# Moving the residual subtraction of the staged embeddings to GpSimd, interleaving the next chunk's gathers with it, and rescheduling the transposes

A Trainium2 kernel in raw Bass, reviewed for correctness before it was run.

## The reference

~~~python
import numpy as np
import jax
import jax.numpy as jnp
def _softmax(x, axis=-1):
    return jax.nn.softmax(x, axis=axis)
def _gelu(x):
    return jax.nn.gelu(x, approximate=True)
def _silu(x):
    return jax.nn.silu(x)
def _sigmoid(x):
    return jax.nn.sigmoid(x)
def _layernorm(x, axis=-1, eps=1e-05):
    m = jnp.mean(x, axis=axis, keepdims=True)
    v = jnp.var(x, axis=axis, keepdims=True)
    return (x - m) / jnp.sqrt(v + eps)
def _scatter_add(tgt, idx, src, axis=0):
    return tgt.at[idx].add(src)
def _segment_sum(src, seg, n):
    return jax.ops.segment_sum(src, seg, n)
kernel_name = 'mk_dlrm_tower_d1_rec_r8_158832'
def setup_inputs(seed: int=0):
    np.random.seed(seed)
    _w = jnp.asarray
    def _rec_inputs():
        import jax
        import jax.numpy as jnp
        _tk = jax.random.key(seed)
        dense_ctx = jax.random.normal(jax.random.fold_in(_tk, 190), (2048, 16), jnp.float32)
        ids = jnp.stack([jax.random.randint(jax.random.fold_in(_tk, 200 + f), (2048,), 0, v, jnp.int32) for f, v in enumerate([125000, 1000, 12500, 1000, 125000, 1250, 125000, 1250, 1000, 1000, 1000, 1000, 1000, 1000, 1000, 1250, 1250, 12500, 1000, 1000, 1250, 1000, 1000, 1250, 12500, 12500, 12500, 1250, 1000, 1000, 12500, 1250, 12500, 1250, 1250, 1250, 1250, 1250, 1250, 1250])], axis=1)
        tbl_0 = 0.05 * jax.random.normal(jax.random.fold_in(_tk, 500 + 0), (125000, 64), jnp.float32)
        tbl_1 = 0.05 * jax.random.normal(jax.random.fold_in(_tk, 500 + 1), (1000, 64), jnp.float32)
        tbl_2 = 0.05 * jax.random.normal(jax.random.fold_in(_tk, 500 + 2), (12500, 64), jnp.float32)
        tbl_3 = 0.05 * jax.random.normal(jax.random.fold_in(_tk, 500 + 3), (1000, 64), jnp.float32)
        tbl_4 = 0.05 * jax.random.normal(jax.random.fold_in(_tk, 500 + 4), (125000, 64), jnp.float32)
        tbl_5 = 0.05 * jax.random.normal(jax.random.fold_in(_tk, 500 + 5), (1250, 64), jnp.float32)
        tbl_6 = 0.05 * jax.random.normal(jax.random.fold_in(_tk, 500 + 6), (125000, 64), jnp.float32)
        tbl_7 = 0.05 * jax.random.normal(jax.random.fold_in(_tk, 500 + 7), (1250, 64), jnp.float32)
        tbl_8 = 0.05 * jax.random.normal(jax.random.fold_in(_tk, 500 + 8), (1000, 64), jnp.float32)
        tbl_9 = 0.05 * jax.random.normal(jax.random.fold_in(_tk, 500 + 9), (1000, 64), jnp.float32)
        tbl_10 = 0.05 * jax.random.normal(jax.random.fold_in(_tk, 500 + 10), (1000, 64), jnp.float32)
        tbl_11 = 0.05 * jax.random.normal(jax.random.fold_in(_tk, 500 + 11), (1000, 64), jnp.float32)
        tbl_12 = 0.05 * jax.random.normal(jax.random.fold_in(_tk, 500 + 12), (1000, 64), jnp.float32)
        tbl_13 = 0.05 * jax.random.normal(jax.random.fold_in(_tk, 500 + 13), (1000, 64), jnp.float32)
        tbl_14 = 0.05 * jax.random.normal(jax.random.fold_in(_tk, 500 + 14), (1000, 64), jnp.float32)
        tbl_15 = 0.05 * jax.random.normal(jax.random.fold_in(_tk, 500 + 15), (1250, 64), jnp.float32)
        tbl_16 = 0.05 * jax.random.normal(jax.random.fold_in(_tk, 500 + 16), (1250, 64), jnp.float32)
        tbl_17 = 0.05 * jax.random.normal(jax.random.fold_in(_tk, 500 + 17), (12500, 64), jnp.float32)
        tbl_18 = 0.05 * jax.random.normal(jax.random.fold_in(_tk, 500 + 18), (1000, 64), jnp.float32)
        tbl_19 = 0.05 * jax.random.normal(jax.random.fold_in(_tk, 500 + 19), (1000, 64), jnp.float32)
        tbl_20 = 0.05 * jax.random.normal(jax.random.fold_in(_tk, 500 + 20), (1250, 64), jnp.float32)
        tbl_21 = 0.05 * jax.random.normal(jax.random.fold_in(_tk, 500 + 21), (1000, 64), jnp.float32)
        tbl_22 = 0.05 * jax.random.normal(jax.random.fold_in(_tk, 500 + 22), (1000, 64), jnp.float32)
        tbl_23 = 0.05 * jax.random.normal(jax.random.fold_in(_tk, 500 + 23), (1250, 64), jnp.float32)
        tbl_24 = 0.05 * jax.random.normal(jax.random.fold_in(_tk, 500 + 24), (12500, 64), jnp.float32)
        tbl_25 = 0.05 * jax.random.normal(jax.random.fold_in(_tk, 500 + 25), (12500, 64), jnp.float32)
        tbl_26 = 0.05 * jax.random.normal(jax.random.fold_in(_tk, 500 + 26), (12500, 64), jnp.float32)
        tbl_27 = 0.05 * jax.random.normal(jax.random.fold_in(_tk, 500 + 27), (1250, 64), jnp.float32)
        tbl_28 = 0.05 * jax.random.normal(jax.random.fold_in(_tk, 500 + 28), (1000, 64), jnp.float32)
        tbl_29 = 0.05 * jax.random.normal(jax.random.fold_in(_tk, 500 + 29), (1000, 64), jnp.float32)
        tbl_30 = 0.05 * jax.random.normal(jax.random.fold_in(_tk, 500 + 30), (12500, 64), jnp.float32)
        tbl_31 = 0.05 * jax.random.normal(jax.random.fold_in(_tk, 500 + 31), (1250, 64), jnp.float32)
        tbl_32 = 0.05 * jax.random.normal(jax.random.fold_in(_tk, 500 + 32), (12500, 64), jnp.float32)
        tbl_33 = 0.05 * jax.random.normal(jax.random.fold_in(_tk, 500 + 33), (1250, 64), jnp.float32)
        tbl_34 = 0.05 * jax.random.normal(jax.random.fold_in(_tk, 500 + 34), (1250, 64), jnp.float32)
        tbl_35 = 0.05 * jax.random.normal(jax.random.fold_in(_tk, 500 + 35), (1250, 64), jnp.float32)
        tbl_36 = 0.05 * jax.random.normal(jax.random.fold_in(_tk, 500 + 36), (1250, 64), jnp.float32)
        tbl_37 = 0.05 * jax.random.normal(jax.random.fold_in(_tk, 500 + 37), (1250, 64), jnp.float32)
        tbl_38 = 0.05 * jax.random.normal(jax.random.fold_in(_tk, 500 + 38), (1250, 64), jnp.float32)
        tbl_39 = 0.05 * jax.random.normal(jax.random.fold_in(_tk, 500 + 39), (1250, 64), jnp.float32)
        _rk = jax.random.fold_in(_tk, 7)
        W_top1 = 0.0354441 * jax.random.normal(jax.random.fold_in(_tk, 801), (796, 512), jnp.float32)
        W_top2 = 0.0441942 * jax.random.normal(jax.random.fold_in(_tk, 802), (512, 256), jnp.float32)
        W_top3 = 0.0625 * jax.random.normal(jax.random.fold_in(_tk, 803), (256, 1), jnp.float32)
        b_top1 = jnp.zeros((512,), jnp.float32)
        b_top2 = jnp.zeros((256,), jnp.float32)
        return (dense_ctx, ids, tbl_0, tbl_1, tbl_2, tbl_3, tbl_4, tbl_5, tbl_6, tbl_7, tbl_8, tbl_9, tbl_10, tbl_11, tbl_12, tbl_13, tbl_14, tbl_15, tbl_16, tbl_17, tbl_18, tbl_19, tbl_20, tbl_21, tbl_22, tbl_23, tbl_24, tbl_25, tbl_26, tbl_27, tbl_28, tbl_29, tbl_30, tbl_31, tbl_32, tbl_33, tbl_34, tbl_35, tbl_36, tbl_37, tbl_38, tbl_39, W_top1, b_top1, W_top2, b_top2, W_top3)
    dense_ctx, ids, tbl_0, tbl_1, tbl_2, tbl_3, tbl_4, tbl_5, tbl_6, tbl_7, tbl_8, tbl_9, tbl_10, tbl_11, tbl_12, tbl_13, tbl_14, tbl_15, tbl_16, tbl_17, tbl_18, tbl_19, tbl_20, tbl_21, tbl_22, tbl_23, tbl_24, tbl_25, tbl_26, tbl_27, tbl_28, tbl_29, tbl_30, tbl_31, tbl_32, tbl_33, tbl_34, tbl_35, tbl_36, tbl_37, tbl_38, tbl_39, W_top1, b_top1, W_top2, b_top2, W_top3 = _rec_inputs()
    def _L0_rec_setup():
        import jax, jax.numpy as jnp
        import numpy as np
        def _pair_indices(num_fields):
            i_idx, j_idx = np.triu_indices(num_fields, k=1)
            return (jnp.asarray(i_idx), jnp.asarray(j_idx))
        key = jax.random.key(seed)
        k1, k2 = jax.random.split(key)
        B, F, D = (256, 40, 64)
        P = F * (F - 1) // 2
        x = jax.random.normal(k1, (B, F, D), dtype=jnp.float32)
        W = jax.random.normal(k2, (P, D, D), dtype=jnp.float32) * (1.0 / np.sqrt(D))
        return {'x': x, 'W': W}
    _L0_rec_all = _L0_rec_setup()
    _L0_rec_in = {k: v for k, v in _L0_rec_all.items() if k in ('W',)}
    del _L0_rec_all
    return {'dense_ctx': dense_ctx, 'ids': ids, 'tbl_0': tbl_0, 'tbl_1': tbl_1, 'tbl_2': tbl_2, 'tbl_3': tbl_3, 'tbl_4': tbl_4, 'tbl_5': tbl_5, 'tbl_6': tbl_6, 'tbl_7': tbl_7, 'tbl_8': tbl_8, 'tbl_9': tbl_9, 'tbl_10': tbl_10, 'tbl_11': tbl_11, 'tbl_12': tbl_12, 'tbl_13': tbl_13, 'tbl_14': tbl_14, 'tbl_15': tbl_15, 'tbl_16': tbl_16, 'tbl_17': tbl_17, 'tbl_18': tbl_18, 'tbl_19': tbl_19, 'tbl_20': tbl_20, 'tbl_21': tbl_21, 'tbl_22': tbl_22, 'tbl_23': tbl_23, 'tbl_24': tbl_24, 'tbl_25': tbl_25, 'tbl_26': tbl_26, 'tbl_27': tbl_27, 'tbl_28': tbl_28, 'tbl_29': tbl_29, 'tbl_30': tbl_30, 'tbl_31': tbl_31, 'tbl_32': tbl_32, 'tbl_33': tbl_33, 'tbl_34': tbl_34, 'tbl_35': tbl_35, 'tbl_36': tbl_36, 'tbl_37': tbl_37, 'tbl_38': tbl_38, 'tbl_39': tbl_39, 'W_top1': W_top1, 'b_top1': b_top1, 'W_top2': W_top2, 'b_top2': b_top2, 'W_top3': W_top3, 'L0_rec_W': _L0_rec_in['W']}
def reference(dense_ctx, ids, tbl_0, tbl_1, tbl_2, tbl_3, tbl_4, tbl_5, tbl_6, tbl_7, tbl_8, tbl_9, tbl_10, tbl_11, tbl_12, tbl_13, tbl_14, tbl_15, tbl_16, tbl_17, tbl_18, tbl_19, tbl_20, tbl_21, tbl_22, tbl_23, tbl_24, tbl_25, tbl_26, tbl_27, tbl_28, tbl_29, tbl_30, tbl_31, tbl_32, tbl_33, tbl_34, tbl_35, tbl_36, tbl_37, tbl_38, tbl_39, W_top1, b_top1, W_top2, b_top2, W_top3, L0_rec_W):
    import jax
    import jax.numpy as jnp
    def _L0_rec_ref(x, W):
        import jax, jax.numpy as jnp
        import numpy as np
        def _pair_indices(num_fields):
            i_idx, j_idx = np.triu_indices(num_fields, k=1)
            return (jnp.asarray(i_idx), jnp.asarray(j_idx))
        B, F, D = x.shape
        i_idx, j_idx = _pair_indices(F)
        vi = x[:, i_idx, :]
        vj = x[:, j_idx, :]
        viW = jnp.einsum('bpd,pde->bpe', vi, W)
        out = jnp.einsum('bpe,bpe->bp', viW, vj)
        return out
    e = jnp.stack([tbl_0[ids[:, 0]], tbl_1[ids[:, 1]], tbl_2[ids[:, 2]], tbl_3[ids[:, 3]], tbl_4[ids[:, 4]], tbl_5[ids[:, 5]], tbl_6[ids[:, 6]], tbl_7[ids[:, 7]], tbl_8[ids[:, 8]], tbl_9[ids[:, 9]], tbl_10[ids[:, 10]], tbl_11[ids[:, 11]], tbl_12[ids[:, 12]], tbl_13[ids[:, 13]], tbl_14[ids[:, 14]], tbl_15[ids[:, 15]], tbl_16[ids[:, 16]], tbl_17[ids[:, 17]], tbl_18[ids[:, 18]], tbl_19[ids[:, 19]], tbl_20[ids[:, 20]], tbl_21[ids[:, 21]], tbl_22[ids[:, 22]], tbl_23[ids[:, 23]], tbl_24[ids[:, 24]], tbl_25[ids[:, 25]], tbl_26[ids[:, 26]], tbl_27[ids[:, 27]], tbl_28[ids[:, 28]], tbl_29[ids[:, 29]], tbl_30[ids[:, 30]], tbl_31[ids[:, 31]], tbl_32[ids[:, 32]], tbl_33[ids[:, 33]], tbl_34[ids[:, 34]], tbl_35[ids[:, 35]], tbl_36[ids[:, 36]], tbl_37[ids[:, 37]], tbl_38[ids[:, 38]], tbl_39[ids[:, 39]]], axis=1)
    z = _L0_rec_ref(e, L0_rec_W)
    z = z.reshape(z.shape[0], -1)
    h = jnp.concatenate([z, dense_ctx], axis=1)
    h = jnp.maximum(h @ W_top1 + b_top1, 0.0)
    h = jnp.maximum(h @ W_top2 + b_top2, 0.0)
    y = h @ W_top3
    return y
_drawn_inputs = setup_inputs
def setup_inputs(seed=0):
    import zlib
    import numpy as np
    out = dict(_drawn_inputs(seed))
    spreads = {'b_top1': (0.0, 0.1), 'b_top2': (0.0, 0.1)}
    factors = {}
    for name, (base, spread) in spreads.items():
        noise = np.random.default_rng([zlib.crc32(name.encode()), seed]).standard_normal(out[name].shape)
        drawn = base * np.exp(spread * noise) if base else spread * noise
        out[name] = jnp.asarray(drawn.astype(out[name].dtype))
    for name, factor in factors.items():
        out[name] = (out[name] * factor).astype(out[name].dtype)
    return out
~~~

## The kernel before

This version passed the check below.

~~~python
import concourse.bass as bass
from concourse import mybir
from contextlib import ExitStack
BATCH, FIELDS, DIM = 2048, 40, 64
PAIRS = FIELDS * (FIELDS - 1) // 2
DENSE, H1, H2 = 16, 512, 256
VOCAB = [125000, 1000, 12500, 1000, 125000, 1250, 125000, 1250, 1000, 1000, 1000, 1000, 1000, 1000, 1000,
         1250, 1250, 12500, 1000, 1000, 1250, 1000, 1000, 1250, 12500, 12500, 12500, 1250, 1000, 1000,
         12500, 1250, 12500, 1250, 1250, 1250, 1250, 1250, 1250, 1250]
P = 128
CB = 512
CHUNKS = BATCH // CB
SUB = CB // P
T = FIELDS // 2
def step_list(blocks):
    steps, visits = [], []
    for lo, hi in blocks:
        for k in range(hi):
            first = len(steps)
            if k % 2 and k > lo:
                steps.append((len(visits), k - 1, None))
                visits[-1][2] = first
            steps += [(len(visits), k, t) for t in range(max(lo, k + 1), hi)]
            visits.append([k, first, len(steps) - 1])
    return steps, visits
N = T * T // 2
ZSTEPS = 32
ZG = -(-N // ZSTEPS)
DENSE_ROW = 96
LASTK = DENSE_ROW + DENSE
WS = 5
WSLOTS = N // WS
WRING = 4
RAWRING = 2
WCOLS = 2 * P
XRING = 4
GRING = 4
PRING = 4
UBUF = 3
TSTEPS = T // 2
LAG = 2
M1, M2 = H1 // P, H2 // P
TOP_GROUPS = M1 + M2 + 1
TOP_AT = 2
BATCHES = N // 2
def z_place(n, h):
    g = n // ZSTEPS
    s = 2 * (n - g * ZSTEPS) + h
    ways = 3 if g == ZG - 1 else 4
    return g, s % ways, s // ways
def pair(i, j):
    return i * FIELDS - i * (i + 1) // 2 + (j - i - 1)
TOPS = ([(1, m, q, q == ZG - 1) for m in range(M1) for q in range(ZG)] +
        [(2, m, q, q == M1 - 1) for m in range(M2) for q in range(M1)] +
        [(3, 0, q, q == M2 - 1) for q in range(M2)])
class Plan:
    def __init__(self, first, prefetch):
        self.first = first
        self.steps, self.visits = step_list([(0, 4), (4, 8), (8, 12), (12, T)] if first else [(0, T)])
        assert len(self.steps) == N and len(self.visits) % XRING == 0
        where = {s[1:]: n for n, s in enumerate(step_list([(0, T)])[0])}
        self.image = [where[s[1:]] for s in self.steps]
        out = []
        tops = [] if first else list(TOPS)
        own = 0
        staged = 0 if first else 2
        split = 0
        later = []
        ahead = [84 + 12 * i if first else 12 + 19 * i for i in range(TSTEPS)]
        def need(t):
            nonlocal own
            while first and own <= t // 2:
                out.append(("transpose", 0, own))
                own += 1
        for n, (v, k, t) in enumerate(self.steps):
            need(k + 1 if t is None else t)
            while later and later[0][0] <= n:
                out.append(later.pop(0)[1])
            while staged < len(self.visits) and self.visits[max(staged - 2, 0)][1] <= n and (
                    not first or self.visits[staged][0] // 2 < own):
                out.append(("stage", 0, staged))
                later.append((n if staged <= v + 1 else n + 2, ("spread", 0, staged)))
                staged += 1
            while later and later[0][0] <= n:
                out.append(later.pop(0)[1])
            while first and split < WSLOTS and (split - WRING + 1) * WS <= n:
                out.append(("split", split))
                split += 1
            if n >= TOP_AT and tops:
                out.append(("top", tops.pop(0)))
            out.append(("pairs", n))
            if prefetch and n in ahead:
                out.append(("transpose", 1, ahead.index(n)))
            if n % 2 and n >= LAG + 1:
                out.append(("sum", (n - 1 - LAG) // 2))
        assert staged == len(self.visits) and not later
        out += [("sum", j) for j in range((N - LAG) // 2, BATCHES)]
        if prefetch:
            out += [("stage", 1, 0), ("stage", 1, 1), ("spread", 1, 0), ("spread", 1, 1)]
        out.append(("last z",))
        self.order = out
        uses = [o for o in out if o[0] in ("pairs", "transpose")]
        self.buffer = {o: i % UBUF for i, o in enumerate(uses)}
        self.before = {o: uses[i - UBUF] if i >= UBUF else None for i, o in enumerate(uses)}
    def z_rows(self):
        out = []
        for n, (_, k, t) in enumerate(self.steps):
            for h in (0, 1):
                g, c, q = z_place(n, h)
                row = g * P + 32 * c + 2 * q
                if t is None:
                    out.append((row + 1, pair(2 * (k + h), 2 * (k + h) + 1)))
                else:
                    out += [(row + e, pair(2 * k + h, 2 * t + e)) for e in (0, 1)]
        return out
FIRST, MIDDLE, LAST = Plan(True, True), Plan(False, True), Plan(False, False)
def visits_before(c):
    if isinstance(c, int) and c == 0:
        return 0
    return len(FIRST.visits) + (c - 1) * T
def pair_tower(nc, ids, tables, w_pairs, dense, w1_first, w1_rest, b1, w2, b2, w3, y):
    f32, f32r = mybir.dt.float32, mybir.dt.float32r
    i32, u32 = mybir.dt.int32, mybir.dt.uint32
    ALU = mybir.AluOpType
    ACT = mybir.ActivationFunctionType
    ctx = ExitStack()
    with ctx:
        def sb(name, shape, dt=f32):
            return ctx.enter_context(nc.sbuf_tensor(name, shape, dt))
        def sem(name):
            return ctx.enter_context(nc.semaphore(name))
        w_split = nc.dram_tensor("w_split", (P, N * WCOLS), f32, kind="Internal").ap()
        weights = sb("weights", [P, WRING, WS * WCOLS], f32r)
        staged = sb("staged", [P, XRING, 2, 2, CB], f32r)
        index = sb("index", [P, CHUNKS * SUB * FIELDS], i32)
        index_now = sb("index_now", [P, SUB * FIELDS], i32)
        gathered = sb("gathered", [P, GRING, SUB, 2 * DIM])
        emb = sb("emb", [P, 2 * T, CB])
        prod = sb("prod", [P, PRING, 2, CB])
        z = sb("z", [P, ZG, CB])
        hidden = sb("hidden", [P, (M1 + M2) * CB])
        h1 = hidden[:, 0:M1 * CB].rearrange("p (m n) -> p m n", m=M1)
        h2 = hidden[:, M1 * CB:(M1 + M2) * CB].rearrange("p (m n) -> p m n", m=M2)
        raw = hidden[:, 0:RAWRING * WS * WCOLS].rearrange("p (r n) -> p r n", r=RAWRING)
        ysb = sb("ysb", [1, CB])
        w1s = sb("w1s", [P, ZG, H1])
        w2s = sb("w2s", [P, M1, H2])
        w3s = sb("w3s", [P, M2])
        b1s = sb("b1s", [P, M1])
        b2s = sb("b2s", [P, M2])
        ident = sb("ident", [P, P])
        band = sb("band", [P, 62])
        u = ctx.enter_context(nc.psum_tensor("u", [P, UBUF, 2, CB], f32))
        zacc = ctx.enter_context(nc.psum_tensor("zacc", [P, CB], f32))
        tacc = ctx.enter_context(nc.psum_tensor("tacc", [P, CB], f32))
        index_loaded = sem("index_loaded")
        index_copied = sem("index_copied")
        small_loaded = sem("small_loaded")
        w1_loaded = sem("w1_loaded")
        dense_loaded = sem("dense_loaded")
        ident_made = sem("ident_made")
        band_made = sem("band_made")
        raw_loaded = [sem(f"raw_loaded{i}") for i in range(RAWRING)]
        high_ready = sem("high_ready")
        split_ready = sem("split_ready")
        w_stored = [sem(f"w_stored{i}") for i in range(WRING)]
        w_loaded = [sem(f"w_loaded{i}") for i in range(WRING)]
        rows_gathered = [sem(f"rows_gathered{i}") for i in range(GRING)]
        rows_transposed = sem("rows_transposed")
        emb_ready = sem("emb_ready")
        x_high = sem("x_high")
        x_low = sem("x_low")
        staged_ready = sem("staged_ready")
        u_ready = sem("u_ready")
        prod_ready = sem("prod_ready")
        sums_done = sem("sums_done")
        z_copied = sem("z_copied")
        top_ready = sem("top_ready")
        top_copied = sem("top_copied")
        out_stored = sem("out_stored")
        block = ctx.enter_context(nc.Block())
        def emb_base(c, ahead):
            if isinstance(c, int):
                return (c + ahead) % 2 * T
            return (c - 1) * T if ahead else (2 - c) * T
        def alone(engine, c):
            if not isinstance(c, int):
                engine.nop(nofuse=True)
        def chunks(engine, body):
            body(0, FIRST)
            with engine.Fori(1, CHUNKS - 1) as c:
                body(c, MIDDLE)
            body(CHUNKS - 1, LAST)
        @block.sync
        def _(sp):
            sp.dma_start(index[:, :], ids[:, :]).then_inc(index_loaded, 16)
            def load_raw(s):
                if s >= RAWRING:
                    sp.wait_ge(split_ready, s - RAWRING + 1)
                for r in range(WS):
                    at = FIRST.image[s * WS + r] * WCOLS
                    for half in (0, 1):
                        sp.dma_start(raw[half * DIM:(half + 1) * DIM, s % RAWRING, r * WCOLS:(r + 1) * WCOLS],
                                     w_pairs[:, at:at + WCOLS]).then_inc(raw_loaded[s % RAWRING], 16)
            for s in range(RAWRING):
                load_raw(s)
            sp.dma_start(w2s[:, :, :], w2).then_inc(small_loaded, 16)
            sp.dma_start(w3s[:, :], w3).then_inc(small_loaded, 16)
            sp.dma_start(b1s[:, :], b1).then_inc(small_loaded, 16)
            sp.dma_start(b2s[:, :], b2).then_inc(small_loaded, 16)
            sp.dma_start(w1s[:, :, :], w1_first).then_inc(w1_loaded, 16)
            for s in range(WSLOTS):
                sp.wait_ge(split_ready, s + 1)
                for r in range(WS):
                    at = FIRST.image[s * WS + r] * WCOLS
                    sp.dma_start(w_split[:, at:at + WCOLS], weights[:, s % WRING, r * WCOLS:(r + 1) * WCOLS].bitcast(f32)
                                 ).then_inc(w_stored[s % WRING], 16)
                if s + RAWRING < WSLOTS:
                    load_raw(s + RAWRING)
            for i in range(WRING):
                sp.wait_ge(w_stored[i], WSLOTS // WRING * WS * 16)
            def load(c):
                for s in range(WSLOTS):
                    sp.wait_ge(u_ready, c * N + (s - WRING + 1) * WS)
                    sp.dma_start(weights[:, s % WRING, :].bitcast(f32),
                                 w_split[:, s * WS * WCOLS:(s + 1) * WS * WCOLS]).then_inc(w_loaded[s % WRING], 16)
            with sp.Fori(1, CHUNKS) as c:
                load(c)
        @block.gpsimd
        def _(pool):
            pool.memset(ident[:, :], 0.0).then_inc(ident_made, 1)
            pool.wait_ge(ident_made, 1)
            pool.affine_select(out=ident[:, :], in_=ident[:, :], compare_op=ALU.not_equal, fill=1.0, base=0,
                               pattern=[[-1, P]], channel_multiplier=1).then_inc(ident_made, 1)
            pool.wait_ge(index_loaded, 16)
            def gather_chunk(c):
                if not (isinstance(c, int) and c == 0):
                    for i in range(GRING):
                        pool.wait_ge(rows_gathered[i], c * (T // GRING * 2 * SUB * 16))
                pool.tensor_copy(index_now[:, :], index[:, bass.ds(c * SUB * FIELDS, SUB * FIELDS)]
                                 ).then_inc(index_copied, 1)
                pool.wait_ge(index_copied, c + 1)
                for t in range(T):
                    if not (isinstance(c, int) and c == 0 and t < GRING):
                        pool.wait_ge(rows_transposed, c * TSTEPS + (t - GRING) // 2 + 1)
                    alone(pool, c)
                    for s in range(SUB):
                        for e in (0, 1):
                            f = 2 * t + e
                            col = s * FIELDS + f
                            pool.indirect_dma_start(
                                out=gathered[:, t % GRING, s, e * DIM:(e + 1) * DIM], out_offset=None,
                                in_=tables[f],
                                in_offset=bass.IndirectOffsetOnAxis(
                                    ap=index_now[:, col:col + 1].bitcast(u32), axis=0),
                            ).then_inc(rows_gathered[t % GRING], 16)
            gather_chunk(0)
            with pool.Fori(1, CHUNKS) as c:
                gather_chunk(c)
        def slot_is_new(c, v):
            return isinstance(c, int) and c == 0 and v < XRING
        def staged_slot_free(engine, c, v, plan):
            if v >= XRING:
                engine.wait_ge(u_ready, c * N + plan.visits[v - XRING][2] + 1)
            elif not slot_is_new(c, v):
                engine.wait_ge(u_ready, (c - 1) * N + last_use(v) + 1)
        def last_use(v):
            return max(p.visits[len(p.visits) - XRING + v][2] for p in (FIRST, MIDDLE))
        @block.scalar
        def _(act):
            def copy_emb(c, ahead, i, plan):
                act.wait_ge(rows_transposed, (c + ahead) * TSTEPS + i + 1)
                if not (isinstance(c, int) and c + ahead < 2):
                    act.wait_ge(prod_ready, (c + ahead - 1) * N)
                alone(act, c)
                nc.scalar.activation(emb[:, bass.ds(emb_base(c, ahead) + 2 * i, 2), :],
                                     u[:, plan.buffer["transpose", ahead, i], :, :], ACT.Copy).then_inc(emb_ready, 1)
            def stage(c, ahead, v, plan):
                k = MIDDLE.visits[v][0] if ahead else plan.visits[v][0]
                act.wait_ge(emb_ready, (c + ahead) * TSTEPS + k // 2 + 1)
                staged_slot_free(act, c + ahead, v, plan)
                alone(act, c)
                for e in (0, 1):
                    x = emb[e * DIM:(e + 1) * DIM, bass.ds(emb_base(c, ahead) + k, 1), :].rearrange("p o n -> p (o n)")
                    for half in (0, 1):
                        ins = nc.scalar.activation(staged[half * DIM:(half + 1) * DIM, v % XRING, e, 0, :], x,
                                                   ACT.Copy)
                ins.then_inc(x_high, 1)
            def spread(c, ahead, v):
                act.wait_ge(x_low, visits_before(c + ahead) + v + 1)
                for e in (0, 1):
                    low = staged[:, v % XRING, e, 1, :]
                    ins = nc.scalar.activation(low[(1 - e) * DIM:(2 - e) * DIM, :],
                                               low[e * DIM:(e + 1) * DIM, :].bitcast(f32), ACT.Copy)
                ins.then_inc(staged_ready, 1)
            def split_high(s):
                act.wait_ge(raw_loaded[s % RAWRING], (s // RAWRING + 1) * 2 * WS * 16)
                if s >= WRING:
                    act.wait_ge(u_ready, (s - WRING + 1) * WS)
                    act.wait_ge(w_stored[s % WRING], s // WRING * WS * 16)
                nc.scalar.activation(weights[:, s % WRING, :], raw[:, s % RAWRING, :], ACT.Copy
                                     ).then_inc(high_ready, 1)
            def copy_z(c, g):
                act.wait_ge(sums_done, c * BATCHES + min((g + 1) * ZSTEPS // 2, BATCHES))
                if g == 0 and not (isinstance(c, int) and c == 0):
                    act.wait_ge(top_ready, (c - 1) * TOP_GROUPS + M1)
                rows = DENSE_ROW if g == ZG - 1 else P
                nc.scalar.activation(z[0:rows, g, :], zacc[0:rows, :], ACT.Copy).then_inc(z_copied, 1)
                if g == 0:
                    act.dma_start(z[DENSE_ROW:LASTK, ZG - 1, :],
                                  dense[:, bass.ds(c * CB, CB)]).then_inc(dense_loaded, 16)
            def copy_top(c, item):
                layer, m, _, _ = item
                done = {1: 0, 2: M1, 3: M1 + M2}[layer] + m
                act.wait_ge(top_ready, c * TOP_GROUPS + done + 1)
                if layer == 1:
                    ins = nc.scalar.activation(h1[:, m, :], tacc[:, :], ACT.Relu, bias=b1s[:, m:m + 1])
                elif layer == 2:
                    ins = nc.scalar.activation(h2[:, m, :], tacc[:, :], ACT.Relu, bias=b2s[:, m:m + 1])
                else:
                    ins = nc.scalar.activation(ysb[0:1, :], tacc[0:1, :], ACT.Copy)
                ins.then_inc(top_copied, 1)
                if layer == 3:
                    act.wait_ge(top_copied, (c + 1) * TOP_GROUPS)
                    act.dma_start(y[:, bass.ds(c * CB, CB)], ysb[0:1, :]).then_inc(out_stored, 16)
                    act.wait_ge(out_stored, (c + 1) * 16)
            def body(c, plan):
                for o in plan.order:
                    if o[0] == "transpose":
                        copy_emb(c, o[1], o[2], plan)
                    elif o[0] == "stage":
                        stage(c, o[1], o[2], plan)
                    elif o[0] == "spread":
                        spread(c, o[1], o[2])
                    elif o[0] == "split":
                        split_high(o[1])
                    elif o[0] == "sum" and (o[1] + 1) * 2 % ZSTEPS == 0:
                        copy_z(c, (o[1] + 1) * 2 // ZSTEPS - 1)
                    elif o[0] == "last z":
                        copy_z(c, ZG - 1)
                    elif o[0] == "top" and o[1][3]:
                        copy_top(c - 1, o[1])
                        if o[1][0] == 1 and o[1][1] == M1 - 1 and plan is MIDDLE:
                            act.dma_start(w1s[:, :, :], w1_rest).then_inc(w1_loaded, 16)
            act.wait_ge(small_loaded, 4 * 16)
            chunks(act, body)
            for item in TOPS:
                if item[3]:
                    copy_top(CHUNKS - 1, item)
        @block.vector
        def _(dve):
            dve.memset(band[:, :], 0.0).then_inc(band_made, 1)
            dve.wait_ge(band_made, 1)
            dve.memset(band[0:DIM, 30:31], 1.0).then_inc(band_made, 1)
            dve.memset(band[DIM:P, 31:32], 1.0).then_inc(band_made, 1)
            def low_parts(c, ahead, v, plan):
                k = MIDDLE.visits[v][0] if ahead else plan.visits[v][0]
                dve.wait_ge(x_high, visits_before(c + ahead) + v + 1)
                alone(dve, c)
                for e in (0, 1):
                    own = slice(e * DIM, (e + 1) * DIM)
                    x = emb[own, bass.ds(emb_base(c, ahead) + k, 1), :].rearrange("p o n -> p (o n)")
                    ins = nc.vector.tensor_tensor(staged[own, v % XRING, e, 1, :], x,
                                                  staged[own, v % XRING, e, 0, :].bitcast(f32), ALU.subtract)
                ins.then_inc(x_low, 1)
            def split_low(s):
                dve.wait_ge(high_ready, s + 1)
                w = weights[DIM:P, s % WRING, :]
                nc.vector.tensor_tensor(w, raw[DIM:P, s % RAWRING, :], w.bitcast(f32), ALU.subtract
                                        ).then_inc(split_ready, 1)
            def multiply(c, n, plan):
                _, k, t = plan.steps[n]
                if plan is FIRST:
                    dve.wait_ge(emb_ready, (k + 1 if t is None else t) // 2 + 1)
                elif n == 0:
                    dve.wait_ge(emb_ready, (c + 1) * TSTEPS)
                dve.wait_ge(u_ready, c * N + n + 1)
                if not (isinstance(c, int) and c * N + n < PRING):
                    dve.wait_ge(sums_done, c * BATCHES + (n - PRING) // 2 + 1)
                alone(dve, c)
                if t is None:
                    x = emb[:, bass.ds(emb_base(c, 0) + k, 2), :]
                else:
                    x = emb[:, bass.ds(emb_base(c, 0) + t, 1), :].broadcast_to([P, 2, CB])
                nc.vector.tensor_tensor(prod[:, n % PRING, :, :], u[:, plan.buffer["pairs", n], :, :], x,
                                        ALU.mult).then_inc(prod_ready, 1)
            def body(c, plan):
                for o in plan.order:
                    if o[0] == "stage":
                        low_parts(c, o[1], o[2], plan)
                    elif o[0] == "split":
                        split_low(o[1])
                    elif o[0] == "pairs":
                        multiply(c, o[1], plan)
            chunks(dve, body)
        @block.tensor
        def _(pe):
            def transpose_step(c, ahead, i, b):
                for h in (0, 1):
                    t = 2 * i + h
                    turns = (c + ahead) * (T // GRING) + t // GRING + 1
                    pe.wait_ge(rows_gathered[t % GRING], turns * (2 * SUB * 16))
                    for s in range(SUB):
                        last = nc.tensor.transpose(u[:, b, h, s * P:(s + 1) * P],
                                                   gathered[:, t % GRING, s, :], ident[:, :])
                last.then_inc(rows_transposed, 1)
            def pair_step(c, n, plan):
                v, k, t = plan.steps[n]
                s = n // WS
                if n % WS == 0:
                    if plan is FIRST:
                        pe.wait_ge(split_ready, s + 1)
                    else:
                        pe.wait_ge(w_loaded[s % WRING], ((c - 1) * (WSLOTS // WRING) + s // WRING + 1) * 16)
                if n == plan.visits[v][1] or n == 0:
                    pe.wait_ge(staged_ready, visits_before(c) + v + 1)
                for h in (0, 1):
                    w0 = (n % WS * 2 + h) * P
                    w = weights[:, s % WRING, w0:w0 + P]
                    x = staged[:, (v if t is not None else v - 1 + h) % XRING, h if t is not None else 0, :, :]
                    for part in (0, 1):
                        last = nc.tensor.matmul(u[:, plan.buffer["pairs", n], h, :], w, x[:, part, :],
                                                start=(part == 0), stop=(part == 1))
                last.then_inc(u_ready, 1)
            def sum_step(c, j):
                pe.wait_ge(prod_ready, c * N + 2 * j + 2)
                if j % (ZSTEPS // 2) == 0 and not (isinstance(c, int) and c == 0 and j == 0):
                    pe.wait_ge(z_copied, c * ZG + j // (ZSTEPS // 2))
                for n in (2 * j, 2 * j + 1):
                    for h in (0, 1):
                        g, cg, q = z_place(n, h)
                        end = not any(z_place(s // 2, s % 2)[:2] == (g, cg) for s in range(2 * n + h + 1, 2 * N))
                        last = nc.tensor.matmul(zacc[32 * cg:32 * cg + 32, :], band[:, 30 - 2 * q:62 - 2 * q],
                                                prod[:, n % PRING, h, :], start=(q == 0), stop=end)
                last.then_inc(sums_done, 1)
            def top_step(c, item):
                layer, m, q, end = item
                if q == 0:
                    group = {1: 0, 2: M1, 3: M1 + M2}[layer] + m
                    if not (isinstance(c, int) and c == 0 and group == 0):
                        if isinstance(c, int) or group:
                            pe.wait_ge(top_copied, c * TOP_GROUPS + group)
                if layer == 1 and m == 0:
                    pe.wait_ge(z_copied, c * ZG + q + 1)
                    if q == 0:
                        pe.wait_ge(w1_loaded, (min(c, 2) + 1) * 16 if isinstance(c, int) else (c + 1) * 16)
                    if q == ZG - 1:
                        pe.wait_ge(dense_loaded, (c + 1) * 16)
                if layer == 1:
                    rows = LASTK if q == ZG - 1 else P
                    last = nc.tensor.matmul(tacc[:, :], w1s[0:rows, q, m * P:(m + 1) * P], z[0:rows, q, :],
                                            start=(q == 0), stop=end)
                elif layer == 2:
                    last = nc.tensor.matmul(tacc[:, :], w2s[:, q, m * P:(m + 1) * P], h1[:, q, :],
                                            start=(q == 0), stop=end)
                else:
                    last = nc.tensor.matmul(tacc[0:1, :], w3s[:, q:q + 1], h2[:, q, :], start=(q == 0), stop=end)
                if end:
                    last.then_inc(top_ready, 1)
            pe.wait_ge(ident_made, 2)
            pe.wait_ge(band_made, 3)
            pe.wait_ge(small_loaded, 4 * 16)
            def body(c, plan):
                begun = False
                for o in plan.order:
                    if o[0] in ("pairs", "transpose"):
                        if not begun and plan is not FIRST:
                            pe.wait_ge(emb_ready, (c + 1) * TSTEPS)
                            pe.wait_ge(prod_ready, c * N)
                        begun = True
                        if plan.before[o]:
                            if plan.before[o][0] == "pairs":
                                pe.wait_ge(prod_ready, c * N + plan.before[o][1] + 1)
                            else:
                                pe.wait_ge(emb_ready, (c + plan.before[o][1]) * TSTEPS + plan.before[o][2] + 1)
                    if o[0] == "pairs":
                        pair_step(c, o[1], plan)
                    elif o[0] == "transpose":
                        transpose_step(c, o[1], o[2], plan.buffer[o])
                    elif o[0] == "sum":
                        sum_step(c, o[1])
                    elif o[0] == "top":
                        top_step(c - 1, o[1])
            chunks(pe, body)
            for item in TOPS:
                top_step(CHUNKS - 1, item)
def kernel(**inputs):
    import numpy as np
    import concourse.bacc as bacc
    from concourse.bass_utils import run_bass_kernel_spmd
    nc = bacc.Bacc("TRN2", target_bir_lowering=False, num_devices=1)
    arrays = {}
    def given(name, a):
        a = np.ascontiguousarray(a)
        arrays[name] = a
        return nc.dram_tensor(name, a.shape, mybir.dt.from_np(a.dtype), kind="ExternalInput").ap()
    ids = np.asarray(inputs["ids"])
    ids = given("ids", ids.reshape(CHUNKS * SUB, P, FIELDS).transpose(1, 0, 2).reshape(P, -1))
    tables = [given(f"tbl_{f}", np.asarray(inputs[f"tbl_{f}"])) for f in range(FIELDS)]
    w = np.asarray(inputs["L0_rec_W"])
    w_pairs = np.zeros((DIM, N, 2, P), w.dtype)
    for n, (_, k, t) in enumerate(MIDDLE.steps):
        for h in (0, 1):
            if t is None:
                w_pairs[:, n, h, DIM:] = w[pair(2 * (k + h), 2 * (k + h) + 1)]
            else:
                for e in (0, 1):
                    w_pairs[:, n, h, e * DIM:(e + 1) * DIM] = w[pair(2 * k + h, 2 * t + e)]
    w_pairs = given("w_pairs", w_pairs.reshape(DIM, N * WCOLS))
    top1 = np.asarray(inputs["W_top1"])
    w1 = []
    for name, plan in (("w_top1_first", FIRST), ("w_top1_rest", MIDDLE)):
        rows = np.zeros((ZG * P, H1), top1.dtype)
        for row, p in plan.z_rows():
            rows[row] = top1[p]
        rows[(ZG - 1) * P + DENSE_ROW:(ZG - 1) * P + LASTK] = top1[PAIRS:]
        w1.append(given(name, rows.reshape(ZG, P, H1).transpose(1, 0, 2)))
    w2 = given("w_top2", np.asarray(inputs["W_top2"]).reshape(M1, P, H2).transpose(1, 0, 2))
    w3 = given("w_top3", np.asarray(inputs["W_top3"]).reshape(M2, P).T)
    b1 = given("b_top1", np.asarray(inputs["b_top1"]).reshape(M1, P).T)
    b2 = given("b_top2", np.asarray(inputs["b_top2"]).reshape(M2, P).T)
    dense = given("dense", np.asarray(inputs["dense_ctx"]).T)
    y = nc.dram_tensor("y", (BATCH, 1), mybir.dt.float32, kind="ExternalOutput").ap()
    pair_tower(nc, ids, tables, w_pairs, dense, w1[0], w1[1], b1, w2, b2, w3, y.rearrange("b o -> o b"))
    r = run_bass_kernel_spmd(nc, [arrays], core_ids=[0])
    return r.results[0]["y"]
~~~

## The change

VectorE carries both the pair products and the subtractions that form the low halves of the staged embeddings. The change gives those subtractions to GpSimd for every chunk after the first, so VectorE mostly multiplies. GpSimd now walks the same plan as the other engines: it issues the next chunk's row gathers one field at a time between subtractions, and each transpose is placed after its gathers. Transposes are spread more evenly, and an optional switch for moving weight splits to GpSimd is left off.

~~~diff
--- before.py
+++ after.py
@@ -37,8 +37,9 @@
 GRING = 4
 PRING = 4
 UBUF = 3
 TSTEPS = T // 2
+SPLITP = 0
 LAG = 2
 M1, M2 = H1 // P, H2 // P
 TOP_GROUPS = M1 + M2 + 1
 TOP_AT = 2
@@ -65,16 +66,21 @@
         own = 0
         staged = 0 if first else 2
         split = 0
         later = []
-        ahead = [84 + 12 * i if first else 12 + 19 * i for i in range(TSTEPS)]
+        own_at = {21: 4, 30: 5, 43: 6, 53: 7, 63: 8, 72: 9}
+        ahead = [86 + 11 * i if first else 24 + 17 * i for i in range(TSTEPS)]
+        queue = [(t, e) for t in range(GRING) for e in (0, 1)] if prefetch else []
+        self.owner = ["vector"] * WSLOTS
         def need(t):
             nonlocal own
             while first and own <= t // 2:
                 out.append(("transpose", 0, own))
                 own += 1
         for n, (v, k, t) in enumerate(self.steps):
             need(k + 1 if t is None else t)
+            if n in own_at:
+                need(2 * own_at[n])
             while later and later[0][0] <= n:
                 out.append(later.pop(0)[1])
             while staged < len(self.visits) and self.visits[max(staged - 2, 0)][1] <= n and (
                     not first or self.visits[staged][0] // 2 < own):
@@ -84,17 +90,25 @@
             while later and later[0][0] <= n:
                 out.append(later.pop(0)[1])
             while first and split < WSLOTS and (split - WRING + 1) * WS <= n:
                 out.append(("split", split))
+                if SPLITP and own == TSTEPS and split % SPLITP == 1:
+                    self.owner[split] = "gpsimd"
                 split += 1
             if n >= TOP_AT and tops:
                 out.append(("top", tops.pop(0)))
             out.append(("pairs", n))
             if prefetch and n in ahead:
-                out.append(("transpose", 1, ahead.index(n)))
+                i = ahead.index(n)
+                while queue and queue[0][0] <= 2 * i + 1:
+                    out.append(("gather",) + queue.pop(0))
+                out.append(("transpose", 1, i))
+                queue += [(t, e) for t in (2 * i + GRING, 2 * i + GRING + 1) if t < T for e in (0, 1)]
+            if queue and (not first and n % 3 == 0 or first and own == TSTEPS and (n % 3 == 0 or queue[0][0] < GRING)):
+                out.append(("gather",) + queue.pop(0))
             if n % 2 and n >= LAG + 1:
                 out.append(("sum", (n - 1 - LAG) // 2))
-        assert staged == len(self.visits) and not later
+        assert staged == len(self.visits) and not later and not queue
         out += [("sum", j) for j in range((N - LAG) // 2, BATCHES)]
         if prefetch:
             out += [("stage", 1, 0), ("stage", 1, 1), ("spread", 1, 0), ("spread", 1, 1)]
         out.append(("last z",))
@@ -112,8 +126,10 @@
                     out.append((row + 1, pair(2 * (k + h), 2 * (k + h) + 1)))
                 else:
                     out += [(row + e, pair(2 * k + h, 2 * t + e)) for e in (0, 1)]
         return out
+def split_count(s):
+    return FIRST.owner[:s + 1].count(FIRST.owner[s])
 FIRST, MIDDLE, LAST = Plan(True, True), Plan(False, True), Plan(False, False)
 def visits_before(c):
     if isinstance(c, int) and c == 0:
         return 0
@@ -161,16 +177,17 @@
         ident_made = sem("ident_made")
         band_made = sem("band_made")
         raw_loaded = [sem(f"raw_loaded{i}") for i in range(RAWRING)]
         high_ready = sem("high_ready")
-        split_ready = sem("split_ready")
+        split_ready = {"vector": sem("split_by_vector"), "gpsimd": sem("split_by_gpsimd")}
         w_stored = [sem(f"w_stored{i}") for i in range(WRING)]
         w_loaded = [sem(f"w_loaded{i}") for i in range(WRING)]
         rows_gathered = [sem(f"rows_gathered{i}") for i in range(GRING)]
         rows_transposed = sem("rows_transposed")
         emb_ready = sem("emb_ready")
         x_high = sem("x_high")
-        x_low = sem("x_low")
+        x_low_first = sem("x_low_first")
+        x_low_rest = sem("x_low_rest")
         staged_ready = sem("staged_ready")
         u_ready = sem("u_ready")
         prod_ready = sem("prod_ready")
         sums_done = sem("sums_done")
@@ -190,14 +207,29 @@
             body(0, FIRST)
             with engine.Fori(1, CHUNKS - 1) as c:
                 body(c, MIDDLE)
             body(CHUNKS - 1, LAST)
+        def low_parts(engine, c, ahead, v, plan):
+            k = MIDDLE.visits[v][0] if ahead else plan.visits[v][0]
+            engine.wait_ge(x_high, visits_before(c + ahead) + v + 1)
+            alone(engine, c)
+            for e in (0, 1):
+                own = slice(e * DIM, (e + 1) * DIM)
+                x = emb[own, bass.ds(emb_base(c, ahead) + k, 1), :].rearrange("p o n -> p (o n)")
+                ins = engine.tensor_tensor(staged[own, v % XRING, e, 1, :], x,
+                                           staged[own, v % XRING, e, 0, :].bitcast(f32), ALU.subtract)
+            ins.then_inc(x_low_first if plan is FIRST and not ahead else x_low_rest, 1)
+        def split_low(engine, s):
+            engine.wait_ge(high_ready, s + 1)
+            w = weights[DIM:P, s % WRING, :]
+            engine.tensor_tensor(w, raw[DIM:P, s % RAWRING, :], w.bitcast(f32), ALU.subtract
+                                 ).then_inc(split_ready[FIRST.owner[s]], 1)
         @block.sync
         def _(sp):
             sp.dma_start(index[:, :], ids[:, :]).then_inc(index_loaded, 16)
             def load_raw(s):
                 if s >= RAWRING:
-                    sp.wait_ge(split_ready, s - RAWRING + 1)
+                    sp.wait_ge(split_ready[FIRST.owner[s - RAWRING]], split_count(s - RAWRING))
                 for r in range(WS):
                     at = FIRST.image[s * WS + r] * WCOLS
                     for half in (0, 1):
                         sp.dma_start(raw[half * DIM:(half + 1) * DIM, s % RAWRING, r * WCOLS:(r + 1) * WCOLS],
@@ -209,9 +241,9 @@
             sp.dma_start(b1s[:, :], b1).then_inc(small_loaded, 16)
             sp.dma_start(b2s[:, :], b2).then_inc(small_loaded, 16)
             sp.dma_start(w1s[:, :, :], w1_first).then_inc(w1_loaded, 16)
             for s in range(WSLOTS):
-                sp.wait_ge(split_ready, s + 1)
+                sp.wait_ge(split_ready[FIRST.owner[s]], split_count(s))
                 for r in range(WS):
                     at = FIRST.image[s * WS + r] * WCOLS
                     sp.dma_start(w_split[:, at:at + WCOLS], weights[:, s % WRING, r * WCOLS:(r + 1) * WCOLS].bitcast(f32)
                                  ).then_inc(w_stored[s % WRING], 16)
@@ -232,32 +264,57 @@
             pool.wait_ge(ident_made, 1)
             pool.affine_select(out=ident[:, :], in_=ident[:, :], compare_op=ALU.not_equal, fill=1.0, base=0,
                                pattern=[[-1, P]], channel_multiplier=1).then_inc(ident_made, 1)
             pool.wait_ge(index_loaded, 16)
-            def gather_chunk(c):
+            def copy_index(c):
                 if not (isinstance(c, int) and c == 0):
                     for i in range(GRING):
                         pool.wait_ge(rows_gathered[i], c * (T // GRING * 2 * SUB * 16))
+                alone(pool, c)
                 pool.tensor_copy(index_now[:, :], index[:, bass.ds(c * SUB * FIELDS, SUB * FIELDS)]
                                  ).then_inc(index_copied, 1)
                 pool.wait_ge(index_copied, c + 1)
-                for t in range(T):
-                    if not (isinstance(c, int) and c == 0 and t < GRING):
-                        pool.wait_ge(rows_transposed, c * TSTEPS + (t - GRING) // 2 + 1)
-                    alone(pool, c)
-                    for s in range(SUB):
-                        for e in (0, 1):
-                            f = 2 * t + e
-                            col = s * FIELDS + f
-                            pool.indirect_dma_start(
-                                out=gathered[:, t % GRING, s, e * DIM:(e + 1) * DIM], out_offset=None,
-                                in_=tables[f],
-                                in_offset=bass.IndirectOffsetOnAxis(
-                                    ap=index_now[:, col:col + 1].bitcast(u32), axis=0),
-                            ).then_inc(rows_gathered[t % GRING], 16)
-            gather_chunk(0)
-            with pool.Fori(1, CHUNKS) as c:
-                gather_chunk(c)
+            def gather(c, t, e):
+                if not (isinstance(c, int) and c == 0 and t < GRING):
+                    pool.wait_ge(rows_transposed, c * TSTEPS + (t - GRING) // 2 + 1)
+                pool.nop(nofuse=True)
+                for s in range(SUB):
+                    col = s * FIELDS + 2 * t + e
+                    pool.indirect_dma_start(
+                        out=gathered[:, t % GRING, s, e * DIM:(e + 1) * DIM], out_offset=None,
+                        in_=tables[2 * t + e],
+                        in_offset=bass.IndirectOffsetOnAxis(ap=index_now[:, col:col + 1].bitcast(u32), axis=0),
+                    ).then_inc(rows_gathered[t % GRING], 16)
+            copy_index(0)
+            for t in range(T):
+                for e in (0, 1):
+                    gather(0, t, e)
+            def gathers_landed(c, t, e):
+                for tt, halves in ((t, e + 1), (t - 1, 2)):
+                    if tt >= 0:
+                        pool.wait_ge(rows_gathered[tt % GRING],
+                                     (c * (T // GRING) + tt // GRING) * (2 * SUB * 16) + halves * SUB * 16)
+            def body(c, plan):
+                gathered_last = (c, T - 1, 1)
+                for o in plan.order:
+                    if o[0] == "gather":
+                        if o[1:] == (0, 0):
+                            copy_index(c + 1)
+                        gather(c + 1, o[1], o[2])
+                        gathered_last = (c + 1, o[1], o[2])
+                    elif o[0] == "split" and plan.owner[o[1]] == "gpsimd":
+                        if gathered_last:
+                            gathers_landed(*gathered_last)
+                        split_low(pool, o[1])
+                        pool.wait_ge(split_ready["gpsimd"], split_count(o[1]))
+                        gathered_last = None
+                    elif o[0] == "stage" and not (plan is FIRST and o[1] == 0):
+                        if gathered_last:
+                            gathers_landed(*gathered_last)
+                        low_parts(pool, c, o[1], o[2], plan)
+                        pool.wait_ge(x_low_rest, (c + o[1] - 1) * T + o[2] + 1)
+                        gathered_last = None
+            chunks(pool, body)
         def slot_is_new(c, v):
             return isinstance(c, int) and c == 0 and v < XRING
         def staged_slot_free(engine, c, v, plan):
             if v >= XRING:
@@ -286,9 +343,12 @@
                         ins = nc.scalar.activation(staged[half * DIM:(half + 1) * DIM, v % XRING, e, 0, :], x,
                                                    ACT.Copy)
                 ins.then_inc(x_high, 1)
             def spread(c, ahead, v):
-                act.wait_ge(x_low, visits_before(c + ahead) + v + 1)
+                if isinstance(c, int) and c + ahead == 0:
+                    act.wait_ge(x_low_first, v + 1)
+                else:
+                    act.wait_ge(x_low_rest, (c + ahead - 1) * T + v + 1)
                 for e in (0, 1):
                     low = staged[:, v % XRING, e, 1, :]
                     ins = nc.scalar.activation(low[(1 - e) * DIM:(2 - e) * DIM, :],
                                                low[e * DIM:(e + 1) * DIM, :].bitcast(f32), ACT.Copy)
@@ -352,23 +412,8 @@
             dve.memset(band[:, :], 0.0).then_inc(band_made, 1)
             dve.wait_ge(band_made, 1)
             dve.memset(band[0:DIM, 30:31], 1.0).then_inc(band_made, 1)
             dve.memset(band[DIM:P, 31:32], 1.0).then_inc(band_made, 1)
-            def low_parts(c, ahead, v, plan):
-                k = MIDDLE.visits[v][0] if ahead else plan.visits[v][0]
-                dve.wait_ge(x_high, visits_before(c + ahead) + v + 1)
-                alone(dve, c)
-                for e in (0, 1):
-                    own = slice(e * DIM, (e + 1) * DIM)
-                    x = emb[own, bass.ds(emb_base(c, ahead) + k, 1), :].rearrange("p o n -> p (o n)")
-                    ins = nc.vector.tensor_tensor(staged[own, v % XRING, e, 1, :], x,
-                                                  staged[own, v % XRING, e, 0, :].bitcast(f32), ALU.subtract)
-                ins.then_inc(x_low, 1)
-            def split_low(s):
-                dve.wait_ge(high_ready, s + 1)
-                w = weights[DIM:P, s % WRING, :]
-                nc.vector.tensor_tensor(w, raw[DIM:P, s % RAWRING, :], w.bitcast(f32), ALU.subtract
-                                        ).then_inc(split_ready, 1)
             def multiply(c, n, plan):
                 _, k, t = plan.steps[n]
                 if plan is FIRST:
                     dve.wait_ge(emb_ready, (k + 1 if t is None else t) // 2 + 1)
@@ -385,12 +430,12 @@
                 nc.vector.tensor_tensor(prod[:, n % PRING, :, :], u[:, plan.buffer["pairs", n], :, :], x,
                                         ALU.mult).then_inc(prod_ready, 1)
             def body(c, plan):
                 for o in plan.order:
-                    if o[0] == "stage":
-                        low_parts(c, o[1], o[2], plan)
-                    elif o[0] == "split":
-                        split_low(o[1])
+                    if o[0] == "stage" and plan is FIRST and o[1] == 0:
+                        low_parts(dve, c, o[1], o[2], plan)
+                    elif o[0] == "split" and plan.owner[o[1]] == "vector":
+                        split_low(dve, o[1])
                     elif o[0] == "pairs":
                         multiply(c, o[1], plan)
             chunks(dve, body)
         @block.tensor
@@ -408,9 +453,9 @@
                 v, k, t = plan.steps[n]
                 s = n // WS
                 if n % WS == 0:
                     if plan is FIRST:
-                        pe.wait_ge(split_ready, s + 1)
+                        pe.wait_ge(split_ready[FIRST.owner[s]], split_count(s))
                     else:
                         pe.wait_ge(w_loaded[s % WRING], ((c - 1) * (WSLOTS // WRING) + s // WRING + 1) * 16)
                 if n == plan.visits[v][1] or n == 0:
                     pe.wait_ge(staged_ready, visits_before(c) + v + 1)
~~~

## The check

The check is the build for the chip, then a run in the instruction-level simulator with its race detector on. The run must end, and the outputs must be finite and agree with the reference within bounds. The ways it can end:

A. it passes
B. a data race: two accesses to the same memory (SBUF, PSUM or DRAM) that nothing orders, a PSUM bank conflict among them
C. a semaphore race: a wait that different increments can meet, or an increment or clear that is not ordered with a wait and can change what the wait sees
D. deadlock or hang: instructions wait on each other for ever, whether the build finds the cycle, the simulator stops, or the run times out
E. NaN or inf turns up in an output or on the way
F. wrong values: finite, but they differ from the reference by more than the check allows
G. a read of memory that was never written or still holds another tile's data, or an access out of bounds
H. the build refuses the kernel: no space, an operand or instruction that the hardware rules do not allow, or a check of the builder such as low-precision accumulation
I. the chip stops the program with an error

## The review, before the run

**Deadlock over the new GpSimd order.** GpSimd used to run mainly gathers; it now waits on ACT and PE inside one in-order list. ACT, VectorE, PE and GpSimd walk `plan.order`, so among them each wait must be met by an earlier entry or the same one.
- `gather` for t >= 4 waits for transpose `(t - GRING) // 2`. The queue receives t = 2i+4 and 2i+5 only after `("transpose", 1, i)` is appended.
- Transpose i needs t <= 2i+1, and `while queue and queue[0][0] <= 2 * i + 1` emits those first.
- For t < 4 the waits are (c+1)*10-1 and (c+1)*10, which are the previous chunk's transposes. In FIRST these gathers appear only once `own == TSTEPS`, at n = 72.
- The last prefetch positions are 86+99 = 185 and 24+153 = 177, both below 200. Entry i = 9 drains the queue, so `not queue` holds.
- Chunk 0's up-front gathers need transposes 0 to 7. The low parts that those depend on are VectorE's only, not GpSimd's.
- `own_at` only moves transposes earlier. Transpose i needs gathers that wait for transpose i-2. FIRST's stage positions are unchanged, because the `own` condition binds only at n = 0.

**Counts.** FIRST has 44 visits, so `x_low_first` ends at 44.
- `x_low_rest` gets 1 and 2 from FIRST's ahead stages, then 3..20 and 21, 22 in trip c = 1, and so on to 60. ACT's `(c + ahead - 1) * T + v + 1` and GpSimd's own wait both match.
- With `SPLITP = 0` every owner is "vector", so `split_count(s)` is s+1, as before.
- `rows_gathered` rises 128 per turn and 640 per chunk. LAST waits for (15+4)*128+128 = 2560, the final total.

**Partial DMA waits.** `gathers_landed` may wait for base+64 when only e = 0 was issued. GpSimd is the sole issuer and waits before it issues e = 1, so 64 is everything outstanding in that slot. No other increment can meet the wait.

**`staged`.** GpSimd writes the low half after `x_high`. ACT signals that only after `staged_slot_free`, so PE's old reads come first. ACT's `spread` waits for `x_low_rest`, and PE waits for `staged_ready`. The handover from VectorE in chunk 0 to GpSimd in chunk 1 is ordered through ACT.

**`emb`.** `copy_emb` overwrites chunk c-1's half after `prod_ready` c*N. That no longer covers the subtraction, which has left VectorE. ACT has itself waited on `x_low_*` for every spread of chunk c-1 earlier in its stream, so the read is still ordered before the overwrite. VectorE's multiplies have their own `emb_ready` wait.

**`index_now` and `gathered`.** `copy_index(c + 1)` waits for all four slots at (c+1)*640 and then for its own copy. Slot reuse waits for `rows_transposed`. The new loop order keeps `col = s * FIELDS + 2 * t + e` paired with `tables[2 * t + e]`.

**PSUM.** `u`, `zacc` and `tacc` still fill eight banks. `buffer` and `before` are recomputed from the new order. The subtraction has no PSUM operand, so GpSimd is allowed it.

**Least trusted place.** `low_parts` on GpSimd issues two instructions, partitions 0-63 then 64-127, and only the second increments. The Trainium skill's GPSIMD Engine Reference says consecutive Pool instructions do not synchronise the cores. It also says an instruction completes only when all eight cores are done, idle ones included, and each core takes instructions in order. So the second completion covers the first. Neither instruction reads what the other wrote, and a wait follows each visit.

The other open point is the float32r output on GpSimd. Shapes, start partitions and operand dtypes are those VectorE used, and no supplied rule forbids it. A register-indexed operand on GpSimd already appeared in the index copy, and `alone` separates register waits from it.

**Numerics.** The same fp32 subtraction runs on another engine. `z_rows` and the weight image depend on steps that did not change.

Chances: A 0.79, B 0.06, C 0.03, D 0.05, E 0.01, F 0.02, G 0.01, H 0.03, I 0.00.

Forecast: A

## The result

The version passed the check.

## An earlier try

An earlier version of this change deadlocked:

~~~text
DeadlockException: Deadlock detected!
simulate(): machine quiescent with 39 timeline(s) still parked — deadlock:
  core 0 I-1646: parked on SemWait { wait: SyncWait { sync_type: semaphore, id: 109, ant_name: Some("high_ready"), wait_mode: sem_ge_imm, wait_value: Some(26), wait_reg: None }, receive_overhead_ns: 35 }
  core 0 I-1649: parked on DeviceAcquire { device: Engine { engine: Pool, component: WAIT_STAGE }, role: OTHER, parts: DeviceParts { mask: 65535, mode: 0 } }
  core 0 I-3721: parked on SemWait { wait: SyncWait { sync_type: semaphore, id: 124, ant_name: Some("rows_transposed"), wait_mode: sem_ge_imm, wait_value: Some(13), wait_reg: None }, receive_overhead_ns: 8 }
  core 0 I-3724: parked on DeviceAcquire { device: Engine { engine: Activation, component: WAIT_STAGE }, role: OTHER, parts: DeviceParts { mask: 65535, mode: 0 } }
  core 0 I-504: parked on SemWait { wait: SyncWait { sync_type: semaphore, id: 111, ant_name: Some("split_by_gpsimd"), wait_mode: sem_ge_imm, wait_value: Some(4), wait_reg: None }, receive_overhead_ns: 0 }
[cut]
~~~

From that version to this one:

~~~diff
--- before.py
+++ after.py
@@ -38,6 +38,7 @@
 PRING = 4
 UBUF = 3
 TSTEPS = T // 2
+SPLITP = 0
 LAG = 2
 M1, M2 = H1 // P, H2 // P
 TOP_GROUPS = M1 + M2 + 1
@@ -66,7 +67,8 @@
         staged = 0 if first else 2
         split = 0
         later = []
-        ahead = [84 + 12 * i if first else 24 + 17 * i for i in range(TSTEPS)]
+        own_at = {21: 4, 30: 5, 43: 6, 53: 7, 63: 8, 72: 9}
+        ahead = [86 + 11 * i if first else 24 + 17 * i for i in range(TSTEPS)]
         queue = [(t, e) for t in range(GRING) for e in (0, 1)] if prefetch else []
         self.owner = ["vector"] * WSLOTS
         def need(t):
@@ -76,6 +78,8 @@
                 own += 1
         for n, (v, k, t) in enumerate(self.steps):
             need(k + 1 if t is None else t)
+            if n in own_at:
+                need(2 * own_at[n])
             while later and later[0][0] <= n:
                 out.append(later.pop(0)[1])
             while staged < len(self.visits) and self.visits[max(staged - 2, 0)][1] <= n and (
@@ -87,7 +91,7 @@
                 out.append(later.pop(0)[1])
             while first and split < WSLOTS and (split - WRING + 1) * WS <= n:
                 out.append(("split", split))
-                if own == TSTEPS and split % 2:
+                if SPLITP and own == TSTEPS and split % SPLITP == 1:
                     self.owner[split] = "gpsimd"
                 split += 1
             if n >= TOP_AT and tops:
@@ -95,9 +99,11 @@
             out.append(("pairs", n))
             if prefetch and n in ahead:
                 i = ahead.index(n)
+                while queue and queue[0][0] <= 2 * i + 1:
+                    out.append(("gather",) + queue.pop(0))
                 out.append(("transpose", 1, i))
                 queue += [(t, e) for t in (2 * i + GRING, 2 * i + GRING + 1) if t < T for e in (0, 1)]
-            if queue and n % 3 == 0 and (not first or own == TSTEPS):
+            if queue and (not first and n % 3 == 0 or first and own == TSTEPS and (n % 3 == 0 or queue[0][0] < GRING)):
                 out.append(("gather",) + queue.pop(0))
             if n % 2 and n >= LAG + 1:
                 out.append(("sum", (n - 1 - LAG) // 2))
~~~

## Why

**The order on GpSimd.** The earlier try settles which danger was real. ACT, VectorE, PE and GpSimd walk one `plan.order`, so an engine that waits at one entry holds back its own later entries, which a partner standing at an earlier entry may need.

In that try, FIRST reached `own == TSTEPS` at n = 78 and issued gathers only at multiples of 3. The eight gathers for t = 0..3 took n = 78 to 99. Those for t = 4 and `(5, 0)` took 102, 105 and 108, and `(5, 1)` fell at 111. Transpose 2 stood at 84 + 24 = 108, and split 25 at 5 * (25 - 3) = 110.

From n = 78 on, odd splits went to GpSimd; the first four are 19, 21, 23 and 25. So split 25 waits for `high_ready` 26 and is the fourth count of `split_by_gpsimd`. Both numbers stand in the message, along with `rows_transposed` 13, which is ACT's `copy_emb` for transpose 2.

In code order:
- ACT has `copy_emb` (n = 108) before `split_high(25)` (n = 110).
- GpSimd has split 25 (n = 110) before gather `(5, 1)` (n = 111).

ACT waited for PE's transpose 2, PE needed `(5, 1)`, GpSimd stood at split 25 before it, and split 25 waited for ACT. No line for PE stands in the part of the message shown. Its part follows from the code and the diff.

**Why this version is free of it.** `SPLITP = 0` leaves every split to VectorE. In FIRST, GpSimd then meets no ACT wait until the last two ahead stages.

The schedule moved as well. `own_at` brings `own == TSTEPS` to n = 72, and `queue[0][0] < GRING` issues the first eight gathers at 72 to 79. Transpose 0 comes at 86. Transpose 2 is at 108, with `(5, 1)` at 96. The last gather, `(19, 1)`, is at 180, before transpose 9 at 185.

In MIDDLE, GpSimd also waits on ACT for each stage, but gathers run at n = 0 to 21 and then right after each of transposes 0 to 7. The last falls at 153, before transposes 8 and 9 at 160 and 177.

Counted this way, `while queue and queue[0][0] <= 2 * i + 1` pops nothing in either plan. It guards against a later change of positions.

**Low halves.** GpSimd writes them after `x_high`, and ACT raises that only after `staged_slot_free`. `spread` waits for `x_low_rest`, and PE waits for `staged_ready`. The values run 1, 2 from FIRST, then 3 to 22, 23 to 42 and 43 to 60. Dropping `- 1` in `(c + ahead - 1) * T` would ask for 20 too many and block ACT (not run).

**`emb` reuse.** `prod_ready` no longer covers the subtraction's read by VectorE's own order. It still covers it through a longer chain: each product waits for `u_ready`, PE's pair steps wait for `staged_ready`, and ACT raises that after its `x_low` wait. ACT has passed the `x_low_first` or `x_low_rest` wait of every spread of the old chunk before `copy_emb` overwrites that half. If the overwrite moved to an engine that has not made those waits, the order would rest on that longer chain behind `prod_ready` (not run).

**Gather counts.** Each half adds 4 * 16 = 64, and a slot gains 128 per turn. The partial wait of 64 is safe because GpSimd has not yet issued the other half.

**Not settled.** `SPLITP`, `own_at`, the positions and the queue rule changed together. No run separates them. A nonzero `SPLITP` under the new schedule is not run.

## On a chip

`low_parts` on GpSimd signals only on its second instruction, while the first covers partitions 0 to 63. The Trainium skill's GPSIMD Engine Reference says consecutive Pool instructions are not a barrier between cores, and does not spell out whether a later instruction's completion proves that an earlier one's writes have landed; a chip run would have to show it. How GpSimd rounds into a float32r output is covered by nothing shown.

## The review in hindsight

The forecast was right. It rested on the rule "each wait must be met by an earlier entry", which is the rule the earlier try broke, and on seeing that with `SPLITP = 0` every owner is "vector".

There is a small flaw in how it was applied. The review credits `while queue and queue[0][0] <= 2 * i + 1` with emitting the gathers, and says "Entry i = 9 drains the queue". Counting positions shows that this loop pops nothing. The queue is already empty after n = 180 in FIRST and n = 153 in MIDDLE, and the order comes from the early start and the spacing. The conclusion stands, but the line named is only a guard.

The argument about ACT's spreads ordering the reads of `emb` holds by the code, but its remark that `prod_ready` no longer covers the subtraction is too strong, since `prod_ready` still follows those spreads through `staged_ready` and `u_ready`. On the two GpSimd instructions, "the second completion covers the first" goes a little beyond what the page states.

## What to carry to other kernels

When an engine that mainly issued DMAs is also given compute work, list its new waits and place each beside the partner's entry in the shared order. An item that a partner needs must not stand behind a wait that can be met, directly or through another engine, only after the partner has had the item: three positions in n, 108, 110 and 111, made the earlier deadlock. Count the positions of queued work, since a rule such as one item per three steps can fall behind a fixed schedule. When work leaves an engine, look again at every wait that covered its reads only because that engine ran them in order.
